# A change to a kernel

A Trainium2 kernel in Tile. Each change is traced through the code before it is run; then its result is given, and at the end why.

## The inputs

From the reference program:

~~~python
kernel_name = 'mk_adj_preln_d2_adj_512_dbc679'
def setup_inputs(seed: int = 0):
    np.random.seed(seed)
    _w = jnp.asarray
    def _rec_inputs():
        import jax
        import jax.numpy as jnp
        _gk = jax.random.key(seed)
        x = -0.0002928 + 1 * jax.random.normal(jax.random.fold_in(_gk, 1), (4096, 512), jnp.float32)
        _a = jax.random.bernoulli(jax.random.fold_in(_gk, 2), 0.0078125, (4096, 4096))
        _a = jnp.logical_or(_a, jnp.swapaxes(_a, -1, -2))
        _a = jnp.logical_or(_a, jnp.eye(4096, dtype=bool))
        _af = _a.astype(jnp.float32)
        _af = _af * jax.random.uniform(jax.random.fold_in(_gk, 3), (4096, 4096), jnp.float32, 0.05, 5.41998)
        adj = _af
        return x, adj
    x, adj = _rec_inputs()
    def _L0_gnn_setup():
        import jax, jax.numpy as jnp
        import numpy as np
        N = 8192
        D = 512
        key = jax.random.key(seed)
        ks = jax.random.split(key, 6)
        s = 1.0 / np.sqrt(D)
        return {'x': jax.random.normal(ks[0], (N, D), jnp.float32), 'spatial_encoding': jax.random.normal(ks[1], (N, N), jnp.float32), 'edge_encoding': jax.random.normal(ks[2], (N, N), jnp.float32), 'Wq': jax.random.normal(ks[3], (D, D), jnp.float32) * s, 'bq': jnp.zeros((D,), jnp.float32), 'Wk': jax.random.normal(ks[4], (D, D), jnp.float32) * s, 'bk': jnp.zeros((D,), jnp.float32), 'Wv': jax.random.normal(ks[5], (D, D), jnp.float32) * s, 'bv': jnp.zeros((D,), jnp.float32)}
    _L0_gnn_all = _L0_gnn_setup()
    _L0_gnn_in = {k: v for k, v in _L0_gnn_all.items() if k in ('Wq', 'bq', 'Wk', 'bk', 'Wv', 'bv', )}
    del _L0_gnn_all
    def _L1_gnn_setup():
        import jax, jax.numpy as jnp
        import numpy as np
        N, IN_DIM, OUT_DIM, NHEAD = (4096, 512, 64, 8)
        LK_ALPHA = 0.2
        EPS = 1e-06
        NEG_FILL = -32768.0
        key = jax.random.key(seed)
        kx, kw, ka1, ka2, kg = jax.random.split(key, 5)
        x = jax.random.normal(kx, (N, IN_DIM), dtype=jnp.float32)
        lim_w = 1.414 * np.sqrt(6.0 / (IN_DIM + OUT_DIM * NHEAD))
        W = jax.random.uniform(kw, (IN_DIM, OUT_DIM * NHEAD), minval=-lim_w, maxval=lim_w, dtype=jnp.float32)
        lim_a = 1.414 * np.sqrt(6.0 / (OUT_DIM + NHEAD))
        a1 = jax.random.uniform(ka1, (OUT_DIM, NHEAD), minval=-lim_a, maxval=lim_a, dtype=jnp.float32)
        a2 = jax.random.uniform(ka2, (OUT_DIM, NHEAD), minval=-lim_a, maxval=lim_a, dtype=jnp.float32)
        adj = (jax.random.uniform(kg, (N, N)) < 0.05).astype(jnp.float32)
        adj = jnp.maximum(adj, jnp.eye(N, dtype=jnp.float32))
        graph = adj
        mask = adj.astype(bool)
        a_ln = jnp.ones((OUT_DIM,), dtype=jnp.float32)
        b_ln = jnp.zeros((OUT_DIM,), dtype=jnp.float32)
        return {'x': x, 'graph': graph, 'mask': mask, 'W': W, 'a1': a1, 'a2': a2, 'a_ln': a_ln, 'b_ln': b_ln}
    _L1_gnn_all = _L1_gnn_setup()
    _L1_gnn_in = {k: v for k, v in _L1_gnn_all.items() if k in ('W', 'a1', 'a2', 'a_ln', 'b_ln', )}
    del _L1_gnn_all
    return {
        "x": x,
        "adj": adj,
        "L0_gnn_Wq": _L0_gnn_in["Wq"],
        "L0_gnn_bq": _L0_gnn_in["bq"],
        "L0_gnn_Wk": _L0_gnn_in["Wk"],
        "L0_gnn_bk": _L0_gnn_in["bk"],
        "L0_gnn_Wv": _L0_gnn_in["Wv"],
        "L0_gnn_bv": _L0_gnn_in["bv"],
        "L1_gnn_W": _L1_gnn_in["W"],
        "L1_gnn_a1": _L1_gnn_in["a1"],
        "L1_gnn_a2": _L1_gnn_in["a2"],
        "L1_gnn_a_ln": _L1_gnn_in["a_ln"],
        "L1_gnn_b_ln": _L1_gnn_in["b_ln"],
    }
~~~

## The kernel

This version passes the check below. Parts that the changes do not touch are left out, as marked.

~~~python
import math
from contextlib import ExitStack
import concourse.bass as bass
import concourse.tile as tile
from concourse import mybir
from concourse.bass import ts
from concourse.masks import make_identity
from concourse._compat import with_exitstack
F32 = mybir.dt.float32
BF16 = mybir.dt.bfloat16
AF = mybir.ActivationFunctionType
ALU = mybir.AluOpType
# ... lines 13 to 15 left out
P = 128
N = 4096
D = 512
NH = 8
HD = 64
NB = N // P
SB = 4
# ... lines 23 to 30 left out
GC = 512
NI = N // GC
# ... lines 33 to 87 left out
):
# ... lines 89 to 114 left out
    q_d = dram.tile([NI, P, 7, KC // 2, GC // 2], F32, name="q_d")
    vt_d = dram.tile([NB // 2, P, 3, D // 2], F32, name="vt_d")
    x1_d = dram.tile([NI, 2, P, SB, 2, P], F32, name="x1_d")
# ... lines 118 to 122 left out
    own_d = dram.tile([NI, P, SB, 2, 2, P], F32, name="own_d")
# ... lines 124 to 128 left out
    def inverse_root(engine, pool, v, n, name):
# ... lines 130 to 134 left out
        seq(engine.tensor_scalar(w, w, -0.5, 1.5, ALU.mult, ALU.add))
# ... lines 136 to 155 left out
    def attention_vectors(prod):
# ... lines 157 to 163 left out
        for e in range(2):
            seq(nc.vector.tensor_scalar_mul(aa[e], aa[e], SLOPE))
            seq(nc.vector.tensor_mul(prod, aa[e], over_heads(bln2_sb)))
            seq(nc.vector.tensor_reduce(at_b[:, e, :], prod, AX.X, ALU.add))
            seq(nc.vector.tensor_mul(aa[e], aa[e], over_heads(aln_sb)))
        seq(nc.vector.tensor_scalar(bln2_sb, bln2_sb, 2.0, -1.0, ALU.mult, ALU.add))
# ... lines 170 to 178 left out
        for e in range(2):
            block = ident[:, e * HD : e * HD + HF]
            seq(nc.vector.tensor_mul(back[:, e, 0:HF], block, aln_sb[:, 0:HF]))
            seq(nc.vector.tensor_reduce(mine[:, e : e + 1], block, AX.X, ALU.add))
# ... lines 183 to 185 left out
            seq(nc.vector.scalar_tensor_tensor(
                back[:, e, 0:HD], bln2_sb, one, back[:, e, 0:HD], ALU.mult, ALU.add
            ))
    prep = ctx.enter_context(tc.tile_pool(name="prep", bufs=1))
    HW = D // 2 + NH
    w1_sb = prep.tile([P, KC, 2, HW], F32, name="w1_sb")
# ... lines 192 to 195 left out
    def center_weights():
        for g in range(2):
            w = w1_sb[:, :, g, 0 : D // 2].rearrange("p k (h e) -> p k h e", e=HD)
            m = prep.tile([P, KC, NH // 2], F32, name="w1m", tag="w1m", bufs=1)
            seq(nc.vector.tensor_reduce(m, w, AX.X, ALU.add))
            seq(nc.vector.tensor_scalar_mul(m, m, 1.0 / HD))
            seq(nc.vector.tensor_sub(w, w, m.unsqueeze(3).to_broadcast([P, KC, NH // 2, HD])))
    def weigh_weights(k):
        for e in range(2):
            for g in range(2):
                t = prep.tile([P, NH // 2, HD], F32, name="prod", tag="prod", bufs=2)
# ... lines 207 to 211 left out
                seq(nc.vector.tensor_reduce(
                    w1_sb[:, k, g, first : first + NH // 2], t, AX.X, ALU.add
                ))
    def normalize_rows(ic, rows):
        mv = prep.tile([P, SB, 2], F32, name="lmv", tag="lmv", bufs=1)
        state = {}
        def stats(b):
            means(prep, [rows[:, k, :] for k in range(SB)], "l", mv, range(b, b + 2))
        def deviations():
            v = prep.tile([P, SB], F32, name="lv", tag="lv", bufs=1)
            seq(nc.gpsimd.tensor_scalar_add(v, mv[:, :, 1], LN_EPS))
            r = inverse_root(nc.gpsimd, prep, v, SB, "l")
            shift = prep.tile([P, SB], F32, name="shift", tag="shift", bufs=1)
# ... lines 225 to 244 left out
    with tc.tile_pool(name="rows_in", bufs=2) as rows_in, tc.tile_pool(
        name="early", bufs=2
    ) as early, tc.tile_pool(name="kv", bufs=1) as kv:
        aa.extend(kv.tile([P, NH, HD], F32, name=f"a{e}_sb") for e in (1, 2))
        v = kv.tile([P, NB, D], F32, name="v")
        TILES = [(ic, jt) for ic in range(NI) for jt in range(NB)]
# ... lines 251 to 267 left out
        def load_chunk(ic, queue, factors=range(7)):
# ... lines 269 to 298 left out
        with tc.tile_pool(name="proj_c", bufs=1) as pc, tc.tile_pool(
            name="proj", bufs=2
        ) as work, tc.tile_pool(name="proj_ps", bufs=2, space=PSUM) as psum:
# ... lines 302 to 366 left out
            def queries(sb):
                qs = pc.tile([P, KC, GC], F32, name="qs", tag="qs", bufs=1)
                for o in range(KC):
# ... lines 370 to 375 left out
                    seq(nc.vector.tensor_scalar(
                        sources_of_rows(qs[:, o, :]), pq.rearrange("p (c q r) -> p c q r", c=SB, r=R),
                        c_sb[:, o : o + 1], half_scale, ALU.add, ALU.mult,
                    ))
                ts4 = prep.tile([P, SB, KC // 2, H], F32, name="ts4", tag="x1", bufs=1)
# ... lines 381 to 418 left out
            for k in range(KC):
# ... lines 420 to 425 left out
                seq(nc.scalar.copy(a_sb[:, k, :], pa_ps))
            seq(nc.vector.tensor_reduce(c_sb, wk_rows, AX.X, ALU.add))
# ... lines 428 to 454 left out
        with tc.tile_pool(name="attn", bufs=2) as work, tc.tile_pool(
            name="attn_ps", bufs=2, space=PSUM
        ) as psum:
            later = {}
            turned, probs, sums, rows_of, totals = {}, {}, {}, {}, {}
# ... lines 460 to 466 left out
            tv, factors, rests = {}, {}, []
# ... lines 468 to 470 left out
            def for_layer_1(s):
# ... lines 472 to 476 left out
                seq(nc.vector.scalar_tensor_tensor(gs, ng, G_MASKED / NEG_BIG, aT, ALU.mult, ALU.add))
# ... lines 478 to 494 left out
            def pair_sums(s):
                ic, jt = TILES[s]
                (a11, a21), (a12, a22) = [
                    [p[:, ts(j, H)] for j in range(2)] for p in (probs.pop(s), probs.pop(s + 1))
                ]
                s3, s2, s4 = [
                    work.tile([P, H], F32, name="S", tag="S", bufs=6) for _ in range(3)
                ]
                s1 = a21
                seq(nc.gpsimd.tensor_sub(s3, a11, a21))
                seq(nc.gpsimd.tensor_add(s1, a21, a22))
                seq(nc.gpsimd.tensor_sub(s2, s1, a11))
                seq(nc.gpsimd.tensor_sub(s4, a12, s2))
                if jt == 0:
                    totals[ic] = work.tile([P, GC], F32, name="total", tag="total", bufs=2)
                    total = [totals[ic][:, ts(j, H)] for j in range(2)]
                    seq(nc.gpsimd.tensor_add(total[0], a11, a12))
                    seq(nc.gpsimd.tensor_copy(total[1], s1))
                else:
                    total = [totals[ic][:, ts(j, H)] for j in range(2)]
                    for t, a in ((total[0], a11), (total[0], a12), (total[1], s1)):
                        seq(nc.gpsimd.tensor_add(t, t, a))
                one, two, t = v[:, jt, :], v[:, jt + 1, :], tv.pop(s)
                factors[s] = {
                    1: (a11, one[:, 0:H]), 2: (a12, two[:, 0:H]), 3: (s4, two[:, H:D]),
                    4: (a22, t[:, 2]), 5: (s1, t[:, 0]), 6: (s2, one[:, H:D]), 7: (s3, t[:, 1]),
                }
            def weighted(s, *which):
                ic, jt = TILES[s]
                for i, u in which:
                    if jt == 0 and u == 0:
                        sums.setdefault(ic, {})[i] = psum.tile(
                            [P, 2, H], F32, name=f"M{i}", tag=f"M{i}", bufs=1
                        )
                    a, b = factors[s][i]
                    seq(nc.tensor.matmul(
                        sums[ic][i][:, u, :], a[:, ts(u, P)], b,
                        start=jt == 0 and u == 0, stop=jt == NB - 2,
                        skip_group_check=u == 1,
                    ))
            def stage(s, n, w):
                if n == 0:
                    w["x"] = xz[:, 1]
                    w["z"] = w["alone"] if "alone" in w else xz[:, 0]
                    product(w["z"], s, "A12", "B21", True)
                    product(w["x"], s, "A11", "B11", True)
                    add_part(s, 0, w["z"])
                    add_part(s, 0, w["x"])
                elif n == 1:
                    product(w["z"], s, "S1", "T1", "alone" in w)
                    product(w["x"], s, "S2", "T2", False)
                    add_part(s + 1, 1, w["z"])
                    add_part(s, 1, w["x"])
                elif n == 2:
                    product(w["z"], s, "S4", "B22", False)
                    product(w["x"], s, "S3", "T3", False)
                    add_part(s, 1, w["z"])
                    exponent0(s)
                    add_part(s + 1, 1, w["x"])
                else:
                    product(w["x"], s, "A22", "T4", False)
                    add_part(s + 1, 0, w["x"])
                    exponent0(s + 1)
            def chunk_end(s, ic):
                rows = prep.tile([P, SB, D], F32, name="x1", tag="x1", bufs=1)
                c11, c12, c21, c22 = [
                    rows[:, 2 * j : 2 * j + 2, ts(f, H)] for j in range(2) for f in range(2)
                ]
                m = sums[ic]
                copy, add = nc.scalar.copy, nc.vector.tensor_add
                def divide():
                    for b in range(SB):
                        seq(nc.scalar.activation(
                            rows[:, b, :], rows[:, b, :], AF.Identity,
                            scale=rows_of[ic][:, b : b + 1],
                        ))
                    seq(nc.gpsimd.dma_start(
                        out=rows, in_=x[ts(ic, GC), :].rearrange("(b p) d -> p b d", p=P),
                        accum_op=ALU.add,
                    ))
# ... lines 575 to 580 stand in the diff
                    then((add, c21, c22, m[4]), (add, c22, c22, m[5])),
                    then((add, c12, c12, m[6]), (add, c21, c21, m[6])),
                    then((add, c22, c22, m[6]), (add, c12, c12, m[3])),
                ])
                tasks = normalize_rows(ic, rows)
                if ic + 1 < NI:
                    for d, f, *a in [(1, divide)] + tasks:
                        later.setdefault(s + 2 * d, []).append(lambda f=f, a=a: f(*a))
                else:
                    last_tasks.extend(tasks)
                    rests.append(divide)
            def total_of_rows(ic):
                if ic + 1 < NI:
                    pt4 = psum.tile([P, 2, H], F32, name="pt4", tag="M6", bufs=1)[:, 0, 0:SB]
                else:
                    pt4 = xz[:, 0, 0:SB]
                total = totals.pop(ic)
                for b in range(SB):
                    seq(nc.tensor.matmul(
                        pt4[:, b : b + 1], total[:, ts(b, P)], ones, start=True, stop=True
                    ))
                rows_of[ic] = work.tile([P, SB], F32, name="rinv", tag="rinv", bufs=2)
                seq(nc.vector.reciprocal(rows_of[ic], pt4))
                seq(nc.vector.tensor_tensor(low0, low0, pt4, ALU.min))
                seq(nc.vector.tensor_tensor(high0, high0, pt4, ALU.max))
            ends = []
            for s in range(2):
                swap(s)
                for_layer_1(s)
            load_sums(0)
            w = {"alone": psum.tile([P, 2, H], F32, name="z0", tag="M3", bufs=1)[:, 0]}
            for n in range(4):
                stage(0, n, w)
            pair_sums(0)
            for s in range(2, 4):
                swap(s)
                for_layer_1(s)
            def end():
                if ends:
                    ends.pop(0)()
            for s in range(0, n_tiles, 2):
                ic, jt = TILES[s]
                more, ahead = s + 2 < n_tiles, s + 4 < n_tiles
                last_pair = jt + 2 == NB
                if s % SB == 2 and s + 6 < n_tiles:
                    load_adj0(s + 6)
                if s % SB == 0 and s + SB < n_tiles:
                    load_hidden(TILES[s + SB][1] // SB)
                if more:
                    load_sums(s + 2)
                if jt == 16 and ic + 1 < NI:
                    load_chunk(ic + 1, nc.sync, range(0, 4))
                weighted(s, (1, 0), (1, 1), (7, 0))
                if last_pair:
                    chunk_end(s, ic)
                w = {}
                if more:
                    stage(s + 2, 0, w)
                end()
                weighted(s, (7, 1), (2, 0), (2, 1), (4, 0))
                if ahead:
                    swap(s + 4)
                    for_layer_1(s + 4)
                if more:
                    stage(s + 2, 1, w)
                end()
                weighted(s, (4, 1), (5, 0), (5, 1))
                if more:
                    stage(s + 2, 2, w)
                if jt == NB - 4 and ic + 1 < NI:
# ... lines 651 to 656 stand in the diff
                    for_layer_1(s + 5)
                if more:
                    stage(s + 2, 3, w)
                if last_pair:
                    end()
                    end()
                if more:
# ... lines 664 to 673 stand in the diff
    ) as inputs, tc.tile_pool(name="gat", bufs=1) as gat, tc.tile_pool(
        name="ga", bufs=2
    ) as work, tc.tile_pool(name="ga_ps", bufs=2, space=PSUM) as psum:
        accs = psum.tile([P, 2, GC], F32, name="accs", tag="accs", bufs=1)
        JB = 4
        STEPS = [(ic, hg, jt) for ic in range(NI) for hg in range(NH // HG) for jt in range(NB)]
        n_steps = len(STEPS)
        inverses = gat.tile([P, NI, 2, 2, 2, 4], F32, name="inverses")
        loads, logits, groups = {}, {}, {}
        later = {}
        z1_lefts = [gat.tile([P, GC], BF16, name=f"z1_left{k}") for k in range(2)]
        for z in z1_lefts:
            seq(nc.vector.memset(z, 0.0))
        def load_adj(q):
            ic, _, jt = STEPS[q * JB]
            z2 = inputs.tile([P, JB * P], BF16, name="z2", tag="z2", bufs=2)
            seq(nc.sync.dma_start(
                out=z2, in_=z2_d[:, STEPS[q * JB][1], jt * P : (jt + JB) * P]
            ))
            ng = inputs.tile([P, JB, GC], BF16, name="nb", tag="nb", bufs=2)
            seq(nc.sync.dma_start(
                out=ng, in_=nT_d[jt : jt + JB, :, ts(ic, GC)].rearrange("t p i -> p t i")
            ))
            nx = inputs.tile([P, JB, GC], BF16, name="nx", tag="nx", bufs=2)
            for r in range(2):
                seq(nc.sync.dma_start(
                    out=nx[ts(r, HD)],
                    in_=nT_d[jt : jt + JB, ts(1 - r, HD), ts(ic, GC)].rearrange("t p i -> p t i"),
                ))
            g = adjs.tile([P, JB, GC], F32, name="g", tag="g", bufs=2)
            seq(nc.sync.dma_start(
                out=g, in_=gT_d[jt : jt + JB, :, ts(ic, GC)].rearrange("t p i -> p t i")
            ))
            loads[q] = (g, (ng, nx), z2)
        def cols(ic, hg):
            rows = slice(ic * GC, (ic + 1) * GC)
            return rows, slice(hg * HG * HD, (hg + 1) * HG * HD)
        def open_group(n, queue):
            ic, hg, _ = STEPS[n]
            z1_left = z1_lefts[(2 * ic + hg) % 2]
            for first in (0, HD):
                rows = slice(first, first + 6)
                seq(queue.dma_start(out=z1_left[rows, :], in_=z1_d[rows, hg, ts(ic, GC)]))
            z1 = inputs.tile([P, GC], BF16, name="z1", tag="z1", bufs=2)
            seq(queue.dma_start(out=z1, in_=z1_d[:, hg, ts(ic, GC)]))
            u4 = inputs.tile([P, 2, GC], F32, name="u4", tag="u4", bufs=2)
            groups[ic, hg] = {"z1": z1, "z1_left": z1_left, "u4": u4}
            load_u4(n, 0, queue)
        def load_u4(n, e, queue):
            ic, hg, _ = STEPS[n]
            seq(queue.dma_start(
                out=groups[ic, hg]["u4"][:, e, :].rearrange("p (b i) -> p b i", i=P),
                in_=u4_d[ic * SB : (ic + 1) * SB, hg * HG + 1 + 2 * e, :]
                .unsqueeze(0).to_broadcast([P, SB, P]),
            ))
        def rows_out(ic, hg):
            r, c = cols(ic, hg)
            return out[r, c].rearrange("(b p) d -> p b d", p=P)
        lefts, rights = {}, {}
        def z_product(n, hh, out, start):
            ic, hg, jt = STEPS[n]
            rows = slice(32 * hh, 32 * hh + 6)
            seq(nc.tensor.matmul(
                out, loads[n // JB][2][rows, ts(jt % JB, P)], groups[ic, hg]["z1"][rows, :],
                start=bool(start), stop=False, skip_group_check=not start,
            ))
        def left_sums(n):
            lefts[n] = psum.tile([P, 2, GC], F32, name="l", tag="l", bufs=2)
            ic, hg, jt = STEPS[n]
            for r, c in ((0, 0), (1, 1), (0, 1), (1, 0)):
                seq(nc.tensor.matmul(
                    lefts[n][ts(c, HD), r, :], loads[n // JB][2][ts(r, HD), jt % JB * P + c * HD :][:, :HD],
                    groups[ic, hg]["z1_left"][ts(r, HD), :], start=True, stop=True,
                ))
        def left_relu(n):
            seq(nc.scalar.activation(lefts[n], lefts[n], AF.Relu, scale=4.0))
        def sums(n):
            jt = STEPS[n][2]
            left = lefts[n]
            right = [psum.tile([P, GC], F32, name=f"r{e}", tag=f"r{e}", bufs=1) for e in range(2)]
# ... lines 754 to 768 left out
        def right_leaky(n):
# ... lines 770 to 773 left out
            for e in (1, 0):
                h = hg * HG + 1 + 2 * e
                seq(nc.vector.scalar_tensor_tensor(
                    t[:, 2 + e, :], u4[:, e, :], at2m[:, jt, h : h + 1], right[e], ALU.max, ALU.add
# ... lines 778 to 795 left out
        def finish(n, ic, hg):
# ... lines 797 to 801 left out
            def copies():
                seq(nc.scalar.copy(ob[:, 0, :], accs[:, 0, :]))
# ... lines 804 to 818 left out
            def divide(hf, ks=range(2)):
                v = grp.pop("pt")
                for k in ks:
                    of = v[:, k - ks[0]]
                    rinv = inverses[:, ic, hg, hf, k].rearrange("p (b h) -> p b h", h=2)
                    seq(nc.vector.reciprocal(rinv, of[:, :, :, HD]))
                    seq(nc.vector.tensor_mul(
                        y[:, 2 * k : 2 * k + 2, hf], of[:, :, :, 0:HD],
                        rinv.unsqueeze(3).to_broadcast([P, 2, 2, HD]),
# ... lines 828 to 830 left out
            def add(t, what):
# ... lines 832 to 836 left out
                seq(nc.gpsimd.dma_start(out=to, in_=ap, accum_op=ALU.add))
            def onto(t, other):
                seq(nc.gpsimd.dma_start(out=flat(t), in_=flat(other), accum_op=ALU.add))
# ... lines 840 to 879 left out
            for d, f in (
                (5, lambda: add(y, own_d)), (8, room), (8, negative), (9, positive),
                (10, lambda: exp_of(flat(grp["e"]))), (12, lambda: onto(grp["e"], y)),
                (15, lambda: add(grp["e"], x1_d)), (21, close),
            ):
                later.setdefault((n + d, "end"), []).append(f)
# ... lines 886 to 924 left out
        def variance(r):
# ... lines 926 to 930 left out
            v = prep.tile([P, NH], F32, name="var", tag="var", bufs=2)
            root = prep.tile([P, NH], F32, name="pw", tag="pw", bufs=2)
            deviating[r] = v, root
            seq(nc.vector.tensor_reduce(v, sqs[:, r % 2], AX.X, ALU.add))
            seq(nc.gpsimd.tensor_scalar_max(root, v, 1e-30))
            seq(nc.gpsimd.tensor_tensor(root, root, mhalf[:, 0:NH], ALU.pow))
        def standardize(r):
            ic, b = r // SB, r % SB
            v, root = deviating.pop(r)
            q = prep.tile([P, NH], F32, name="nq", tag="nq", bufs=1)
            w = prep.tile([P, NH], F32, name="nw", tag="nw", bufs=1)
            seq(nc.vector.tensor_mul(q, root, v))
            seq(nc.vector.scalar_tensor_tensor(w, q, -0.5, root, ALU.mult, ALU.mult))
            seq(nc.vector.scalar_tensor_tensor(w, w, 1.5, q, ALU.add, ALU.mult))
            seq(nc.vector.tensor_scalar_add(w, w, STD_EPS))
            seq(nc.vector.reciprocal(v, w))
            if b == 0:
                nX.append(gat.tile([P, SB, NH, HD], F32, name=f"nX{ic}"))
                owns[ic] = chunk_tile("own")
                states[ic] = prep.tile([P, SB, 2, NH], F32, name="at", tag="at", bufs=2)
# ... lines 951 to 966 left out
        def split(ic):
            at = states.pop(ic)
            chunk = slice(ic * SB, (ic + 1) * SB)
            at1s = prep.tile([P, NH, SB], F32, name="at1s", tag="at1s", bufs=2)
            at2c = prep.tile([P, SB, NH], F32, name="at2c", tag="at2c", bufs=1)
            rests = [
                prep.tile([P, SB, NH], F32, name="rest", tag="rest", bufs=2) for _ in range(2)
# ... lines 974 to 981 left out
            yield lambda: seq(nc.vector.tensor_add(
                at, at, at_b.unsqueeze(1).to_broadcast([P, SB, 2, NH])
            ))
            yield lambda: seq(nc.vector.tensor_scalar_mul(at2m[:, chunk, :], at[:, :, 1, :], -4.0))
            yield lambda: seq(nc.vector.tensor_scalar_mul(
                at1s.rearrange("p h b -> p b h"), at[:, :, 0, :], 4.0
            ))
            yield lambda: seq(nc.vector.tensor_mul(
                at2c, at[:, :, 1, :], coef.rearrange("p b g f e -> p b (g f e)")
            ))
            for i in range(3):
                for e in range(2):
                    left = rests[e] if i else lefts_of[e]
                    yield lambda e=e, i=i, left=left: seq(
                        nc.vector.tensor_copy(piece(e, i), by_groups(left))
                    )
                    if i < 2:
                        yield lambda e=e, i=i, left=left: seq(nc.vector.tensor_sub(
                            by_groups(rests[e]), by_groups(left), piece(e, i)
                        ))
        def split_all(ic):
            for f in split(ic):
                f()
        def one_bank(tag):
            return psum.tile([P, GC], F32, name="m", tag=tag, bufs=1)
        def sides(ic, b, tag="r1"):
            m = one_bank(tag)
            r = ic * SB + b
            for kind in range(4):
                seq(nc.tensor.matmul(
                    m[:, ts(kind, P)], parts[:, b, kind].rearrange("p h r -> p (h r)"),
                    ident_b, start=True, stop=True,
                ))
            zc = prep.tile([P, 4, P], BF16, name="zc", tag="zc", bufs=4)
            seq(nc.scalar.copy(zc.rearrange("p k c -> p (k c)"), m))
            seq(nc.sync.dma_start(out=z2_d[:, :, ts(r, P)], in_=zc[:, 0:2, :]))
            for g in range(2):
                seq(nc.sync.dma_start(
                    out=sources_of_rows(z1_d[:, g, ts(ic, GC)])[:, b],
                    in_=zc[:, 2 + g, :].rearrange("p (q r) -> p q r", r=R),
                ))
        def fours(ic, tag="r1"):
            m = one_bank(tag)[: SB * NH, 0:P]
            seq(nc.tensor.transpose(m, at1ss[ic].rearrange("p h b -> p (h b)"), ident))
            u4c = prep.tile([SB * NH, P], F32, name="u4c", tag="u4c", bufs=2)
            seq(nc.scalar.copy(u4c, m))
            rows = slice(ic * SB, (ic + 1) * SB)
            seq(nc.sync.dma_start(
                out=u4_d[rows].rearrange("q h (c r) -> q (h c) r", r=R).rearrange("q x r -> x q r"),
                in_=u4c.rearrange("x (q r) -> x q r", r=R),
            ))
        def store_own(ic, q):
            seq(nc.sync.dma_start(
                out=own_d[ic].rearrange("(c r) b g f d -> b r c (g f d)", r=R)[q],
                in_=owns[ic][ts(q, R)],
            ))
        at_blocks, at1ss = {}, {}
        def at_block(r, f, *a):
            at_blocks.setdefault(r, []).append(lambda: f(*a))
        def first_group():
            open_group(0, nc.sync)
            load_u4(0, 1, nc.sync)
        for ic in range(NI):
            k = SB * ic
            for q in range(SB):
                at_block(k + 5 + q // 2, store_own, ic, q)
            at_block(k + 6, ones_in, ic)
            if ic >= 2:
                at_block(k - 7, load_normalized, ic)
            if ic + 1 == NI:
                break
            places = (k + 6, k + 7, (k + 8, 3), k + 8) if ic + 2 < NI else (
                k + 6, (k + 7, 2), (k + 7, 5), k + 7)
            for b in range(SB):
                at_block(places[b], sides, ic, b)
            if ic + 2 < NI:
                at_block((k + 7, 3), fours, ic)
            else:
                at_block(k + 7, fours, ic, "r0")
        for ic in range(NI - 1):
# ... lines 1062 to 1067 stand in the diff
            load_normalized(ic)
        for r in range(-1, NB):
            if r + 1 < NB:
                turn(r + 1)
            if r >= 0:
                project(r)
                variance(r)
            if r >= 1:
                standardize(r - 1)
            for f in at_blocks.pop(r, []):
                f()
        for r in sorted(at_blocks):
            for f in at_blocks.pop(r):
                at_step(r - NB + 2, f)
        later[0, "mid"] = [lambda: standardize(NB - 1)]
        def some_of(pieces, count):
            for _, f in zip(range(count), pieces):
                f()
        def split_last():
            pieces = split(NI - 1)
            for n in range(2, 10):
                later.setdefault((n, "end"), []).append(lambda: some_of(pieces, 2))
        later[1, "end"] = [split_last]
        for b in range(SB):
            later.setdefault((10 + 2 * b, "mid"), []).append(lambda b=b: sides(NI - 1, b))
        later[18, "mid"] = [lambda: fours(NI - 1)]
        left_sums(0)
        left_relu(0)
        def extra(n, place):
            for f in later.pop((n, place), []):
                f()
        last_in = []
        for n in range(n_steps + 4):
            q = n // JB + 1
            if n == n_steps:
                last_in.append(work.tile([P, HG, GC], F32, name="t", tag="t", bufs=6))
                for k, ap in enumerate((own_d[NI - 1, :, :, 1], x1_d[NI - 1, 1])):
                    seq(nc.sync.dma_start(
                        out=last_in[0][:, 2 * k : 2 * k + 2, :].rearrange("p f c -> p (f c)")
                        .rearrange("p (b d) -> p b d", b=SB),
                        in_=ap.rearrange("p b f d -> p b (f d)"),
                    ))
            if n % JB == 0 and q < n_steps // JB:
                load_adj(q)
            if n + 10 < n_steps and STEPS[n + 10][2] == 0:
                open_group(n + 10, nc.sync)
            if n + 6 < n_steps and STEPS[n + 6][2] == 0:
                load_u4(n + 6, 1, nc.sync)
            if n < n_steps:
                sums(n)
            for f in left.pop(n, []):
                f()
            if n + 1 < n_steps:
                left_sums(n + 1)
            if n < n_steps:
                right_leaky(n)
                right_weigh(n)
            if n + 1 < n_steps:
                left_relu(n + 1)
            done, ready = 0 <= n - 4 < n_steps, 0 <= n - 2 < n_steps
            if done:
                values(n - 4, 0)
            extra(n, "mid")
            if n < n_steps:
                left_weigh(n)
            if done:
                values(n - 4, 1)
                if n % JB == 3:
                    loads.pop((n - 4) // JB)
            if done and STEPS[n - 4][2] == NB - 1:
                if ready:
                    exponent(n - 2, slice(0, 2))
                finish(n, *STEPS[n - 4][:2])
                if ready:
                    exponent(n - 2, slice(2, 4))
            elif ready:
                exponent(n - 2)
            extra(n, "end")
        ends = work.tile([P, 4], F32, name="ends", tag="ends", bufs=1)
        nc.vector.tensor_reduce(ends[:, 0:1], low0, AX.X, ALU.min)
        of_all = inverses.rearrange("p i g f k q -> p (i g f k q)")
        nc.vector.tensor_reduce(ends[:, 1:2], of_all, AX.X, ALU.max)
        nc.vector.tensor_reduce(ends[:, 2:3], high0, AX.X, ALU.max)
        nc.vector.tensor_reduce(ends[:, 3:4], of_all, AX.X, ALU.min)
        good = work.tile([P, 5], F32, name="good", tag="good", bufs=1)
        nc.vector.tensor_scalar(good[:, 0:1], ends[:, 0:1], TINY, None, ALU.is_ge)
        nc.vector.tensor_scalar(good[:, 1:2], ends[:, 1:2], 1.0 / TINY, None, ALU.is_le)
        nc.vector.tensor_scalar(good[:, 2:3], ends[:, 2:3], HUGE0, None, ALU.is_le)
        nc.vector.tensor_scalar(good[:, 3:4], ends[:, 3:4], 1.0 / HUGE1, None, ALU.is_ge)
        nc.vector.tensor_scalar_mul(ends[:, 0:1], ends[:, 0:1], SPREAD)
        nc.vector.tensor_tensor(good[:, 4:5], ends[:, 2:3], ends[:, 0:1], ALU.is_le)
# ... lines 1159 to 1185 left out
):
# ... lines 1187 to 1217 left out
    with tc.tile_pool(name="kv", bufs=1) as kv:
        kT = kv.tile([P, KC, N], F32, name="kT")
        v = kv.tile([P, NB, D], F32, name="v")
        with tc.tile_pool(name="proj_c", bufs=1) as pc, tc.tile_pool(
            name="proj", bufs=2
        ) as work, tc.tile_pool(name="proj_ps", bufs=2, space=PSUM) as psum:
# ... lines 1224 to 1234 left out
            for sb in range(NS):
                hT = relu_layernorm_T(x, sb, work, psum)
                qs = work.tile([P, KC, SB * P], F32, name="qs", tag="qs", bufs=2)
                for o in range(KC):
# ... lines 1239 to 1243 left out
                    nc.vector.tensor_scalar(
                        qs[:, o, :], pq, bq_sb[:, o : o + 1], half_scale, ALU.add, ALU.mult
# ... lines 1246 to 1264 left out
        with tc.tile_pool(name="attn", bufs=2) as work, tc.tile_pool(
            name="attn_ps", bufs=2, space=PSUM
        ) as psum:
# ... lines 1268 to 1275 left out
            def scores(s, qt):
                m8 = work.tile([P, NC], F32, name="m8", tag="m8", bufs=2)
                for c in range(NC):
# ... lines 1279 to 1283 left out
                    nc.vector.tensor_tensor_reduce(
                        out=s[:, ts(c, 512)], in0=ps, in1=s[:, ts(c, 512)], scale=2.0, scalar=LOWEST,
                        op0=ALU.add, op1=ALU.max, accum_out=m8[:, c : c + 1],
# ... lines 1287 to 1290 left out
            def weighted_values(i, s, xi, total):
                rinv = work.tile([P, 1], F32, name="rinv", tag="rinv", bufs=2)
                nc.vector.reciprocal(rinv, total)
# ... lines 1294 to 1301 left out
                for g in range(NC):
# ... lines 1303 to 1306 left out
                    if g % 2:
                        nc.scalar.copy(pT, pt)
# ... lines 1309 to 1315 left out
                nc.vector.scalar_tensor_tensor(o, acc, rinv, xi, ALU.mult, ALU.add)
# ... lines 1317 to 1334 left out
    with tc.tile_pool(name="gat_c", bufs=1) as pc, tc.tile_pool(name="gat_w", bufs=2) as work, tc.tile_pool(
        name="gat_ps", bufs=2, space=PSUM
    ) as psum:
# ... lines 1338 to 1357 left out
        for sb in range(NS):
            hT = relu_layernorm_T(x1_d, sb, work, psum)
            pr = psum.tile([3 * NH, SB * P], F32, name="pr", tag="pr", bufs=2)
            for c in range(SB):
# ... lines 1362 to 1383 left out
                for a, to in ((a1_sb, at1[:, b, :]), (a2_sb, at2)):
                    prod = work.tile([P, D], F32, name="prod", tag="prod", bufs=3)
                    nc.gpsimd.tensor_mul(prod, y, a)
                    nc.vector.tensor_reduce(to, heads(prod), AX.X, ALU.add)
# ... lines 1388 to 1395 left out
            nc.scalar.copy(rows[:, ts(sb, SB * P)], pr)
        nc.vector.tensor_scalar_mul(at1s, at1, SLOPE)
    with tc.tile_pool(name="ga", bufs=2) as work, tc.tile_pool(name="ga_ps", bufs=2, space=PSUM) as psum:
# ... lines 1399 to 1410 left out
        def leaky(n, c):
# ... lines 1412 to 1421 left out
            nc.vector.scalar_tensor_tensor(t, pb, at1[:, i, h : h + 1], t, ALU.add, ALU.max)
        def weigh(n):
# ... lines 1424 to 1427 left out
            nc.vector.tensor_tensor_reduce(
                out=t, in0=t, in1=blocks[i]["neg"], scale=1.0, scalar=LOWEST,
                op0=ALU.add, op1=ALU.max, accum_out=mx,
# ... lines 1431 to 1433 left out
        def finish(i):
# ... lines 1435 to 1439 left out
            nc.vector.scalar_tensor_tensor(e, e, -1.0, b["x"], ALU.add, ALU.add)
            nc.vector.scalar_tensor_tensor(e, y, 0.0, e, ALU.max, ALU.add)
# ... lines 1442 to 1450 left out
        for n, (i, h) in enumerate(ITEMS):
# ... lines 1452 to 1471 left out
            for g in range(NC):
# ... lines 1473 to 1476 left out
                nc.scalar.copy(pT, pt)
# ... lines 1478 to 1483 left out
            rinv = work.tile([P, 1], F32, name="rinv1", tag="rinv1", bufs=2)
            nc.vector.reciprocal(rinv, total)
            nc.vector.scalar_tensor_tensor(
                blocks[i]["y"][:, ts(h, HD)], acc, rinv, nX[:, i, ts(h, HD)], ALU.mult, ALU.add
# ... lines 1488 to 1524 left out
~~~

## The check

Each version is built for the chip and then run in the instruction-level simulator with its race detector on. The run must end, and the outputs must be finite and agree with the reference within bounds. A version can fail by a data race, a semaphore race, a deadlock, NaN or inf, wrong values, a read of memory that it has not written, or a refusal by the build. The simulator fills memory that was never written with NaN and refuses most reads of bytes that still belong to an earlier tile. Tile gives a tile its slot at its first write; tiles of one tag take their slots in the order in which the code first writes them, while other ready work may be reordered; a deadlock over slots is found when the kernel is built.

## Change 1, to the kernel above

~~~diff
--- before.py
+++ after.py
@@ -575,6 +575,13 @@
                 def then(*pairs):
                     return lambda: [seq(f(*a)) for f, *a in pairs]
                 ends.extend([
+                    then((copy, c11, m[1]), (copy, c12, m[1])),
+                    then((add, c22, c11, m[7])),
+                    then((add, c11, c11, m[2]), (add, c21, c22, m[4]),
+                         (add, c12, c12, m[5]), (add, c22, c22, m[5])),
+                    then((add, c12, c12, m[3]), (add, c12, c12, m[6]),
+                         (add, c21, c21, m[6]), (add, c22, c22, m[6])),
+                ] if ic + 1 == NI else [
                     then((copy, c11, m[1])),
                     then((add, c22, c11, m[7])),
                     then((add, c12, c11, m[5]), (add, c11, c11, m[2])),
@@ -651,6 +658,9 @@
                     load_chunk(ic + 1, nc.sync, range(4, 7))
                 if jt == 0 and ic:
                     total_of_rows(ic - 1)
+                if not more:
+                    end()
+                    total_of_rows(ic)
                 weighted(s, (3, 0), (3, 1), (6, 0), (6, 1))
                 if ahead:
                     swap(s + 5)
@@ -664,10 +674,6 @@
                     pair_sums(s + 2)
                 for f in later.pop(s, []):
                     f()
-            total_of_rows(NI - 1)
-            while ends:
-                end()
-            rests[0]()
     nX = []
     with tc.tile_pool(name="ga_g", bufs=2) as adjs, tc.tile_pool(
         name="ga_in", bufs=2
@@ -1062,6 +1068,7 @@
             at_block(SB * ic + 4, split_all, ic)
         for d, f, *a in last_tasks:
             at_block(1 + d, f, *a)
+        at_block(0, rests[0])
         at_block(12, first_group)
         at_block(14, load_adj, 0)
         for ic in range(2):
~~~

### Trace

**Step 1. The hunks.**
- Hunk 1 (`ends.extend`): for `ic + 1 == NI` the queue becomes four entries, and other chunks keep theirs. It touches `rows` (pool `prep`, tag `x1`) and PSUM tiles M1 to M7.
- Hunk 2: when `not more`, one `end()` and `total_of_rows(ic)` run before `weighted(s, (3, 0), ...)`. It touches `xz`, `totals`, tag `rinv`, `low0` and `high0`.
- Hunk 3: removes the tail `total_of_rows(NI - 1)`, the draining loop and `rests[0]()`.
- Hunk 4: `at_block(0, rests[0])` runs `divide` in the following phase.

**Step 2. Does the new list compute the same four blocks?** The old entries give c11 = m1+m2, c12 = m1+m5+m6+m3, c21 = m1+m7+m4+m6 and c22 = m1+m7+m5+m6.

In the new list, entry 1 sets c11 = m1 and c12 = m1. Entry 2 sets c22 = m1+m7. Entry 3 sets c11 += m2, then c21 = c22+m4 while c22 is still m1+m7, then c12 += m5 and c22 += m5. Entry 4 adds m3 and m6 to c12, and m6 to c21 and c22. The results match, and only the rounding order of c12 changes.

Each `add` has at most one PSUM input, since the other is in `rows`. The Trainium skill's page on PSUM allows one PSUM tensor input per Vector instruction. The added `copy` reads PSUM on ScalarE and writes SBUF with shape [128, 2, 256] on both sides.

**Step 3. Is every product complete when its entry is emitted?** NI = 8, NB = 32, so there are 256 tiles and the last trip is s = 254, ic = 7, jt = 30, with `more` false.
- M1 both halves and M7 half 0 are issued, `chunk_end` queues four entries, and `end()` emits entry 1, which reads only m1.
- `weighted(s, (7, 1), (2, 0), (2, 1), (4, 0))` is followed by entry 2, which reads m7, complete.
- `weighted(s, (4, 1), (5, 0), (5, 1))` is followed by the new `end()`, entry 3, which reads m2, m4 and m5, all complete.
- M3 and M6 are issued, then the first `last_pair` `end()` emits entry 4. The second finds `ends` empty and does nothing.

No entry is left for the removed loop. A first trip (s = 0) and a middle trip (ic = 3, jt = 30) have `more` true, so neither hunk 1 nor hunk 2 alters them. Chunk 6's two leftover entries drain in the first trip of chunk 7, well before s = 254.

**Step 4. The moved row totals.** Does `totals[7]` already hold tiles 254 and 255? `pair_sums(s + 2)` ran at the end of trip s = 252, so it does.

`pt4 = xz[:, 0, 0:SB]` is used because ic + 1 = NI. Could an attention product still be open there? No `stage` call occurs in trip 254, and the last writes into `xz` came from `stage(254, ...)` in trip 252. Their readers precede the new matmuls in the trace, and Tile orders two engines on one bank.

Each pt4 column is one matmul with `start=True, stop=True`. Clearing the bank's written-bits harms nothing because no accumulation is open in `xz`. M3 and M6 are separate tiles, and two live tiles never share a bank. `not more` holds only in this trip and the tail call is removed, so `totals.pop(7)` happens once. This place holds.

**Step 5. Values and order of the moved `divide`.** `at_block(0, rests[0])` stores a call without arguments. The loop runs r = -1, then r = 0 with `turn(1)`, `project(0)`, `variance(0)`, and then the block-0 list. The tasks that need the divided rows sit at `1 + d`, so any d of zero or more comes later; the offsets themselves are left out. `rests` inside `split` is local to that function and does not rebind the outer list. `rows` comes from `prep`, entered through `ctx`, so it is still live. The accumulate DMA is issued from GpSimd, which the page on DMA requires.

**Step 6. Which other bytes does `divide` read?** It uses `scale=rows_of[ic][:, b : b + 1]`, and that tile comes from `rows_of[ic] = work.tile([P, SB], F32, name="rinv", tag="rinv", bufs=2)`. When it is made, `work` is the pool `attn`.

The removed `rests[0]()` stood at the indentation of the attention loop, inside that pool's `with`. The new call runs after `nX = []`, once `attn`, `kv`, `early` and `rows_in` have closed and `ga_g`, `ga_in`, `gat` and `ga` have opened. So four ScalarE reads of `rinv` are traced after their pool has given its space back. The value was written (`reciprocal` in trip 254); what is in doubt is who owns the bytes.

**Step 7. What follows from that late read?** A tile's release depends on all its accessors, so `rinv` cannot be released before the four activations. A tile of the new pools that needs that space must wait for the release.

Many first writes of the new phase are traced before block 0: the `z1_lefts` memsets on VectorE, the two opening `load_normalized` calls, `turn(0)`, `turn(1)`, `project(0)` and `variance(0)`. If one of them needs the space held by `rinv`, it waits for `divide`. `divide` is itself placed after that work through `seq`, whose body is left out; its use on nearly every instruction suggests program order per engine. If that order holds, a waiting VectorE or ScalarE instruction also holds everything behind it on its engine.

The cycle is then: early tile of the new phase waits for the release of `rinv`; the release waits for `divide`; `divide` waits behind the early work.

**Step 8. Could the cycle be absent?** The pool sizes are mostly left out, so the address of `rinv` cannot be computed. If no new pool on the bytes of `attn` had a tile first written ahead of block 0, the release would come in time and the values would be right. If instead closing the pool frees the bytes regardless of later readers, the read could meet another tile's data. The documented accessor rule favours waiting over a stale read.

**Step 9. Weighing.** The arithmetic, group completion, totals and task order hold. The one fault met is `divide` reading `rinv` outside the life of its pool. The forecast is a slot cycle found at build, ranked above a read of reused bytes, with a pass possible if the overlapped space is claimed late.

Verdict before the run: it deadlocks (chance of passing: 38 in 100).

### Result

The version deadlocked.

~~~text
DeadlockException: Deadlock detected!
  line 1528, in kernel: with tile.TileContext(nc) as tc:
~~~

## Trying a fix

Steps 6 and 7 found this fault. The message gives only "Deadlock detected!" at line 1528, the enclosing `TileContext`, and names no tile. The repair must give `rinv` a pool open at block 0; `prep` already holds `rows`.

~~~diff
--- before.py
+++ after.py
@@ -607,5 +607,5 @@
                         pt4[:, b : b + 1], total[:, ts(b, P)], ones, start=True, stop=True
                     ))
-                rows_of[ic] = work.tile([P, SB], F32, name="rinv", tag="rinv", bufs=2)
+                rows_of[ic] = prep.tile([P, SB], F32, name="rowinv", tag="rowinv", bufs=1)
                 seq(nc.vector.reciprocal(rows_of[ic], pt4))
                 seq(nc.vector.tensor_tensor(low0, low0, pt4, ALU.min))
~~~

`prep` stays open through both phases, so no new pool needs to wait for `divide` to give back the reciprocals. One buffer suffices: the `divide` of each earlier chunk runs in the first trip of the next chunk, long before the next reciprocal. The new risks are 16 bytes per partition, before padding, in phases whose totals are left out, and a second late reader among left-out lines. Both look smaller than the fault removed. Chance of passing: 83 in 100.

The patched version passed the check.

The pass confirms that moving `rinv` to `prep` ends the deadlock with the late `divide` kept; the patched version was not run on a chip. It cures the fault. It gives up the second buffer of that tag and some bytes of `prep` in every phase. The repair need not be a pool open at block 0: reading the reciprocals before `attn` closes would also remove the late reader, at the cost of part of the move. That was not run.

## Why change 1 failed

The deciding rule is that a reader traced after its pool has closed still counts as a user of that pool, and by default every tile of a newer pool that takes bytes of the closed pool has to wait for all of its users, also users of tiles on other bytes. The wait becomes a deadlock when the reader is itself ordered behind such a tile's first write. The rule comes from the description of Tile; the repair, which changes only where the reciprocals live and how many buffers they have, supports it. Before the change the removed `rests[0]()` protected these lines, because it ran inside the `with` of `attn`.

On a chip. The build stops while the instructions are being ordered, so no program exists and nothing reaches a chip.

The trace in hindsight. The verdict was right, and steps 6 and 7 decided it; both hold. Recounted: NI = 8 and NB = 32 give 256 tiles and a last trip at s = 254; the four entries give the same block sums; one `nX` tile is 4 × 8 × 64 × 4 bytes, 8 KiB.

Step 7 rested on the left-out body of `seq` and on unseen addresses. The result, taken with the repair, answers step 8's doubt: it fits an early tile of a new pool that lies partly on the closed pool's bytes, and a closed pool whose bytes stay held until a later reader has run. Which tile is not shown. Steps 2 to 5 agree with the patched version, which keeps those lines.

To carry over. When a deferred call is moved past the end of a pool's `with`, list every tile its closure reads, including those reached through a dictionary such as `rows_of`, and check that each one's pool is still open where the call now runs. If one is closed, check that no newer pool on its bytes has a tile written ahead of the call; a late reader alone is not a deadlock.
